# A change to a kernel

A Trainium2 kernel in raw Bass. Each change is traced through the code before it is run; then its result is given, and at the end why.

## The inputs

From the reference program:

~~~python
kernel_name = 'mk_macaron_d1_jaxref_r4_28c420'
~~~

The reference program's inputs, by name, type and shape:

~~~text
L0_attn_x: float32 [1, 4096, 256]
L0_attn_Wk: float32 [256, 256]
L0_attn_Wq: float32 [256, 256]
L0_attn_Wv: float32 [256, 256]
L0_attn_Wo: float32 [256, 256]
L0_attn_bo: float32 [256]
L0_attn_kln_g: float32 [16]
L0_attn_kln_b: float32 [16]
L0_attn_qln_g: float32 [16]
L0_attn_qln_b: float32 [16]
L0_ffn_base_W: float32 [256, 256]
L0_ffn_base_b: float32 [256]
L0_ffn_shared_A: float32 [16, 256]
L0_ffn_shared_B: float32 [256, 16]
L0_ffn_routed_A: float32 [6, 16, 256]
L0_ffn_routed_B: float32 [6, 256, 16]
L0_ffn_router_W: float32 [6, 256]
L0_ffn_router_b: float32 [6]
~~~

## The kernel

This version passes the check below. Parts that the changes do not touch are left out, as marked.

~~~python
import concourse.bass as bass
from concourse import mybir
from contextlib import ExitStack
F32 = mybir.dt.float32
F32R = mybir.dt.float32r
BF16 = mybir.dt.bfloat16
I32 = mybir.dt.int32
ALU = mybir.AluOpType
ACTF = mybir.ActivationFunctionType
AX = mybir.AxisListType
class Program:
    def __init__(self, nc, ctx):
        self.nc, self.ctx = nc, ctx
        self.queues = {"pe": [], "dve": [], "act": [], "pool": [], "sp": []}
        self.sems, self.counts, self.owner = {}, {}, {}
        self.waited = {e: {} for e in self.queues}
    def bump(self, name, by, eng):
        if name not in self.sems:
            self.sems[name] = self.ctx.enter_context(self.nc.semaphore(name))
            self.counts[name] = 0
            self.owner[name] = eng
        assert self.owner[name] == eng, name
        self.counts[name] += by
        return (name, self.counts[name])
    def wait(self, eng, *marks):
        for mark in marks:
            if mark is None:
                continue
            name, value = mark
            if self.waited[eng].get(name, 0) >= value:
                continue
            self.waited[eng][name] = value
            sem = self.sems[name]
            self.queues[eng].append(lambda e, sem=sem, value=value: e.wait_ge(sem, value))
    def do(self, eng, issue, after=(), says=None, by=1):
        self.wait(eng, *after)
        if says is None:
            self.queues[eng].append(issue)
            return None
        mark = self.bump(says, by, eng)
        sem = self.sems[says]
        self.queues[eng].append(lambda e: issue(e).then_inc(sem, by))
        return mark
    def dma(self, eng, out, in_, says, after=()):
        return self.do(eng, lambda e: e.dma_start(out, in_), after, says, 16)
    def only_if_zero(self, eng, flag):
        self.queues[eng].append(("if_zero", flag))
        self.saved = dict(self.saved) if hasattr(self, "saved") else {}
        self.saved[eng] = dict(self.waited[eng])
    def end_if(self, eng):
        self.queues[eng].append(("end", None))
        self.waited[eng] = self.saved[eng]
    def emit(self, eng, e):
        guard = None
        for item in self.queues[eng]:
            if isinstance(item, tuple):
                if item[0] == "if_zero":
                    flag = e.value_load(item[1], min_val=0, max_val=1)
                    guard = e.If(flag == 0)
                    guard.__enter__()
                else:
                    guard.__exit__(None, None, None)
            else:
                item(e)
def build(nc, ap, out, always_general=False):
    T, D = 4096, 256
    P = 128
    NT = T // P
    NH, HS = 16, 16
    NE, R = 6, 16
    NR = (NE + 1) * R
    NA = NR + NE
    EPS = 1e-5
    GT = 4
    CH = 512
    NC = T // CH
    TC = CH // P
    PARTS = 3
    Q_PARTS = [0, 0, 1, 1, 0, 2]
    K_PARTS = [0, 1, 0, 1, 2, 0]
    KR = len(Q_PARTS) * HS
    KS = KR + PARTS
    VO = HS
    VL = HS + 1
    VW = PARTS * VL
    UB = 3
    UW = UB * CH
    NEG = -1e30
    SAFE = 60.0
    SCALE = float(D) ** -0.25
    ctx = ExitStack()
    with ctx:
        pr = Program(nc, ctx)
        def sb(name, shape, dt=F32):
            return ctx.enter_context(nc.sbuf_tensor(name, shape, dt))
        def dram(name, shape, dt):
            return nc.dram_tensor(name, shape, dt, kind="Internal").ap()
        parts_d = dram("parts_d", [PARTS, 4, P, T], BF16)
        shift_d = dram("shift_d", [NH, PARTS, T], BF16)
        x = sb("x", [P, NT, D])
        wide = sb("wide", [P, 2, T])
        xnT = wide
        wide_b = wide[:, :, :].rearrange("p a t -> p (a t)").bitcast(BF16)
        ops = wide_b.rearrange("p (s a t) -> p s a t", s=2, a=2)
        ring = sb("ring", [P, 3 * UW])
        probs = ring[:, 0:3 * UW].rearrange("p (s c) -> p s c", s=3)
        rest = sb("rest", [P, 3, UW], BF16)
        HB = 120
        h_all = ring[:, 0:NT * HB].rearrange("p (n c) -> p n c", n=NT)
        big = sb("big", [P, NT * NH * VL])
        o_all = big[:, :].rearrange("p (n h c) -> p n h c", n=NT, h=NH)
        stage = big[:, 0:2 * PARTS * 4 * CH // 2].bitcast(BF16).rearrange(
            "p (s r b t) -> p s r b t", s=2, r=PARTS, b=4)
        vhi_f = sb("vhi", [P, NT * NH * VW], BF16)
        vhi = vhi_f[:, :].rearrange("p (n h c) -> p n h c", n=NT, h=NH)
        ident = sb("ident", [P, P])
# ... lines 117 to 125 left out
        WB = 2 * PARTS * 4 * CH // 2
        qkT = big[:, WB:WB + 4 * D].rearrange("p (a d) -> p a d", a=2)
        vT = big[:, WB + 4 * D:WB + 6 * D].rearrange("p (a d) -> p a d", a=2)
# ... lines 129 to 131 left out
        bo = sb("bo", [P, D])
        gb = sb("gb", [P, 4])
        gbr = sb("gbr", [1, 4, HS])
        bound = sb("bound", [1, 16])
        flag = sb("flag", [1, 1], I32)
        st = sb("st", [P, NT, 6])
        mv = sb("mv", [P, NT, 2])
        rstd = sb("rstd", [P, NT])
        mix = sb("mix", [P, 2 * D + 2 * GT * NE * NE])
        xn = mix[:, 0:2 * D].rearrange("p (s d) -> p s d", s=2)
        gt, eq = (mix[:, 2 * D + i * GT * NE * NE:2 * D + (i + 1) * GT * NE * NE].rearrange(
            "p (n e f) -> p n e f", n=GT, e=NE) for i in range(2))
        lg = sb("lg", [P, GT, NE])
        ex = sb("ex", [P, GT, NE])
        r3 = sb("r3", [P, 4, GT])
        rank = sb("rank", [P, GT, NE])
        wt = sb("wt", [P, NT, NE + 1])
        hw = sb("hw", [P, 2, NR + 1])
        hT = sb("hT", [NR + 1, 2, P])
        sq = ring[:, 0:2 * CH].rearrange("p (s c) -> p s c", s=2)
        qn = ring[:, 2 * CH:4 * CH].rearrange("p (s c) -> p s c", s=2)
        qT = ring[:, 4 * CH:6 * CH].rearrange("p (s c) -> p s c", s=2)
        qr = ring[:, 6 * CH:8 * CH].rearrange("p (s c) -> p s c", s=2)
        vr = ring[:, 8 * CH:9 * CH].rearrange("p (s c) -> p s c", s=2)
        ss = sb("ss", [P, 2, 2 * NH])
        den = sb("den", [P, NT, NH])
# ... lines 158 to 163 left out
        mT = sb("mT", [PARTS * NT, P], BF16)
        ps = ctx.enter_context(nc.psum_tensor("ps", [P, 8 * CH], F32))
        def bank(b, n=1):
            return ps[:, b * CH:(b + n) * CH]
        bank_free = [None] * 8
        def mm(o, lhsT, rhs, start, stop, after=(), says=None):
            return pr.do("pe", lambda e: e.matmul(o, lhsT, rhs, start=start, stop=stop, skip_group_check=True), after, says)
        def tr(o, in_, idn, after=(), says=None):
            return pr.do("pe", lambda e: e.transpose(o, in_, idn), after, says)
        def act(o, in_, f, after=(), says=None, bias=0.0, scale=1.0):
            if f == ACTF.Copy:
                return pr.do("act", lambda e: e.activation(o, in_, f), after, says)
            return pr.do("act", lambda e: e.activation(o, in_, f, bias=bias, scale=scale), after, says)
        def tt(eng, o, a, b, op, after=(), says=None):
            return pr.do(eng, lambda e: e.tensor_tensor(o, a, b, op), after, says)
        def tsc(eng, o, a, s1, s2, op0, op1, after=(), says=None):
            if s2 is None:
                return pr.do(eng, lambda e: e.tensor_scalar(o, a, s1, None, op0), after, says)
            return pr.do(eng, lambda e: e.tensor_scalar(o, a, s1, s2, op0, op1), after, says)
        def stt(o, a, s, b, op0, op1, after=(), says=None):
            return pr.do("dve", lambda e: e.scalar_tensor_tensor(out=o, in0=a, scalar=s, in1=b, op0=op0, op1=op1), after, says)
        def red(o, a, op, after=(), says=None, absolute=False):
            if absolute:
                return pr.do("dve", lambda e: e.tensor_reduce(o, a, AX.X, op, apply_absolute_value=True), after, says)
            return pr.do("dve", lambda e: e.tensor_reduce(o, a, AX.X, op), after, says)
        def recip(o, a, after=(), says=None):
            return pr.do("dve", lambda e: e.reciprocal(o, a), after, says)
        def copy(eng, o, a, after=(), says=None):
            return pr.do(eng, lambda e: e.tensor_copy(o, a), after, says)
        def memset(eng, o, v, after=(), says=None):
            return pr.do(eng, lambda e: e.memset(o, v), after, says)
        def select(o, pattern, cm, base, op, fill, after=(), says=None):
            return pr.do("pool", lambda e: e.affine_select(out=o, in_=o, compare_op=op, fill=fill, base=base,
                                                           pattern=pattern, channel_multiplier=cm), after, says)
# ... lines 198 to 210 left out
        const_ok = memset("pool", mT[:, :], 0.0, says="const")
        x_v = ap["x"][0].rearrange("(n p) d -> p n d", p=P)
        LT = 4
# ... lines 214 to 217 left out
        A_RAW, B_RAW = 1, 2
# ... lines 219 to 221 left out
        raw_b = wraw[:, B_RAW, :, 0:NR]
        pr.dma("act", raw_a[0:R, :], ap["shared_A"], "w_a")
        pr.dma("act", raw_a[R:NR, :], ap["routed_A"].rearrange("e r d -> (e r) d"), "w_a")
        w_a = pr.dma("act", raw_a[NR:NA, :], ap["router_W"], "w_a")
        pr.dma("act", raw_b[:, :, 0:R], ap["shared_B"].rearrange("(b p) r -> p b r", p=P), "w_b")
        for e_ in range(NE):
            w_b = pr.dma("act", raw_b[:, :, R + e_ * R:R + (e_ + 1) * R],
                         ap["routed_B"][e_].rearrange("(b p) r -> p b r", p=P), "w_b")
        w_bias = pr.dma("act", bT[NR:NR + 1, :], ap["base_b"].rearrange("(a n) -> a n", a=1), "w_bias")
        pr.dma("act", rb[:, :], ap["router_b"].partition_broadcast(P), "w_vec")
        w_vec = pr.dma("act", bo[:, :], ap["bo"].partition_broadcast(P), "w_vec")
        for i, name in enumerate(["qln_g", "qln_b", "kln_g", "kln_b"]):
            for h in range(P // HS):
                pr.dma("sp", gb[h * HS:(h + 1) * HS, i:i + 1], ap[name].rearrange("(a n) -> a n", n=1), "gb_in")
            gb_in = pr.dma("sp", gbr[:, i, :], ap[name].rearrange("(a n) -> a n", a=1), "gb_in")
        shift_zero = None
        for h in range(NH):
            shift_zero = pr.dma("sp", shift_d[h].rearrange("r (n t) -> (r n) t", t=P), mT[:, :], "shift_in", [const_ok])
        sc = pr.do("dve", lambda e: e.tensor_scalar_mul(gb[:, :], gb[:, :], SCALE), [gb_in], "bnd")
        red(bound[:, 0:4].unsqueeze(2), gbr[:, :, :], ALU.max, [gb_in], "bnd", absolute=True)
        b1 = red(bound[:, 0:4].unsqueeze(2), gbr[:, :, :], ALU.max, [("bnd", pr.counts["bnd"])], "bnd", absolute=True)
        b2 = tt("dve", gbr[:, :, :], gbr[:, :, :], gbr[:, :, :], ALU.mult, [b1], "bnd")
        b3 = red(bound[:, 4:8].unsqueeze(2), gbr[:, :, :], ALU.add, [b2], "bnd")
        b4 = act(bound[:, 8:12], bound[:, 4:8], ACTF.Sqrt, [b3], "bnd_sqrt")
        bv = bound[:, :].rearrange("a (k b c) -> a k b c", k=4, c=2)
        b5 = stt(bound[:, 12:14], bv[:, 0, :, 0], float(HS) ** 0.5, bv[:, 2, :, 1], ALU.mult, ALU.add, [b4], "bnd")
        b6 = tt("dve", bound[:, 14:15], bound[:, 12:13], bound[:, 13:14], ALU.mult, [b5], "bnd")
        limit = -1.0 if always_general else SAFE
        b7 = tsc("dve", bound[:, 15:16], bound[:, 14:15], SCALE * SCALE, limit, ALU.mult, ALU.is_le, [b6], "bnd")
        flag_ok = copy("dve", flag[:, :], bound[:, 15:16], [b7], "bnd")
        bank_turn = [0]
        def transpose_in(dst, src, rows, after, n_cols=P):
            b = bank_turn[0] % 4
            bank_turn[0] += 1
            t = tr(bank(b)[0:n_cols, 0:rows], src, ident[0:rows, 0:rows], list(after) + [bank_free[b]], "w_tr")
            bank_free[b] = copy("dve", dst, bank(b)[0:n_cols, 0:rows], [t], "w_cp")
            return bank_free[b]
        for ob in range(2):
            for ib in range(2):
                transpose_in(baseT[:, ib, ob * P:(ob + 1) * P], wraw[:, 0, ob, ib * P:(ib + 1) * P], P, [w_base, const_ok])
        for ib in range(2):
            transpose_in(aT[:, ib, :], raw_a[0:NA, ib * P:(ib + 1) * P], NA, [w_a])
        for ob in range(2):
            ffn_w = transpose_in(bT[0:NR, ob * P:(ob + 1) * P], raw_b[:, ob, :], P, [w_b], NR)
        pe_done = ("w_tr", pr.counts["w_tr"])
        def load_weight(slot, name, free, reload):
            return pr.dma("act", wraw[:, slot, :, :], half(ap[name]), f"w_in_{name}", [free])
        wq_in = load_weight(0, "Wq", pe_done, True)
        wk_in = load_weight(1, "Wk", pe_done, True)
        wv_in = load_weight(2, "Wv", pe_done, True)
        def attention_weights():
            for slot, dst, off, ready in ((0, qkT, 0, wq_in), (1, qkT, D, wk_in), (2, vT, 0, wv_in)):
                for ob in range(2):
                    for ib in range(2):
                        m = transpose_in(dst[:, ib, off + ob * P:off + (ob + 1) * P],
                                         wraw[:, slot, ob, ib * P:(ib + 1) * P], P, [ready])
            used = ("w_tr", pr.counts["w_tr"])
            wo_in = load_weight(0, "Wo", used, True)
            for ob in range(2):
                for ib in range(2):
                    m = transpose_in(woT[:, ib, ob * P:(ob + 1) * P], wraw[:, 0, ob, ib * P:(ib + 1) * P], P, [wo_in])
            a1 = red(wmean[:, :, :].rearrange("p a (h c) -> p (a h) c", c=1), qkT[:, :, :].rearrange("p a (h c) -> p (a h) c", c=HS), ALU.add, [m], "w_mean")
            a2 = pr.do("dve", lambda e: e.tensor_scalar_mul(wmean[:, :, :], wmean[:, :, :], 1.0 / HS), [a1], "w_mean")
            for ib in range(2):
                a3 = tt("dve", qkT[:, ib, :].rearrange("p (h c) -> p h c", c=HS), qkT[:, ib, :].rearrange("p (h c) -> p h c", c=HS),
                        wmean[:, ib, :].unsqueeze(2).broadcast_to([P, 2 * NH, HS]), ALU.subtract, [a2], "w_mean")
            return a3
        def skewed(items, stages):
            for t in range(len(items) + len(stages) - 1):
                for k in reversed(range(len(stages))):
                    if 0 <= t - k < len(items):
                        stages[k](items[t - k])
                yield
        def together(*streams):
            streams = [q for q in streams if q is not None]
            while streams:
                for q in list(streams):
                    try:
                        next(q)
                    except StopIteration:
                        streams.remove(q)
        NG = NT // GT
        group = lambda g: list(range(g * GT, (g + 1) * GT))
        rstd_ok = {}
        def stats(g, ready):
            n0, n1 = g * GT, (g + 1) * GT
            for n in range(n0, n1):
                s = pr.do("dve", lambda e, n=n: e.bn_stats(st[:, n, :], x[:, n, :]), [ready(n)], "ln_st")
                yield
            for n in range(n0, n1):
                s2 = pr.do("dve", lambda e, n=n: e.bn_aggr(mv[:, n, :], st[:, n, :]), [s], "ln_st")
            s3 = act(rstd[:, n0:n1], mv[:, n0:n1, 1], ACTF.Sqrt, [s2], "ln_sqrt", bias=eps[:, :])
            yield
            rstd_ok[g] = recip(rstd[:, n0:n1], rstd[:, n0:n1], [s3], "ln_r")
        xn_free = [None, None]
        xn_ok, xnT_ok = {}, {}
        def scale_tile(n):
            s = n % 2
            xn_ok[n] = tsc("dve", xn[:, s, :], x[:, n, :], mv[:, n, 0:1], rstd[:, n:n + 1], ALU.subtract, ALU.mult,
                           [rstd_ok[n // GT], xn_free[s]], "xn")
        def turn_tile(n):
            s = n % 2
            for ib in range(2):
                t = tr(bank(s)[:, ib * P:(ib + 1) * P], xn[:, s, ib * P:(ib + 1) * P], ident[:, :], [xn_ok[n], bank_free[s]], "xn_tr")
            xn_free[s] = t
            xnT_ok[n] = bank_free[s] = act(xnT[:, :, n * P:(n + 1) * P], bank(s)[:, 0:2 * P].rearrange("p (a t) -> p a t", a=2),
                                           ACTF.Copy, [t], "xnT")
        out_v = out[0].rearrange("(n p) d -> p n d", p=P)
        def feed_forward(ready, after_weights, final, before=None):
            done = {}
            h_ok, wts, hw_ok, hT_ok = {}, {}, {}, {}
            hw_free, hT_free = [None, None], [None, None]
            def inner_a(n):
                for ib in range(2):
                    m = mm(bank(2)[:, 0:NA], xnT[:, ib, n * P:(n + 1) * P], aT[:, ib, :], ib == 0, ib == 1,
                           [xnT_ok[n], after_weights, bank_free[2]], "ff_a")
                h_ok[n] = bank_free[2] = act(h_all[:, n, 0:NA], bank(2)[:, 0:NA], ACTF.Copy, [m], "ff_h")
# ... lines 339 to 367 left out
            def weigh(n):
                s = n % 2
                hw_ok[n] = tt("dve", hw[:, s, 0:NR].rearrange("p (e r) -> p e r", r=R), h_all[:, n, 0:NR].rearrange("p (e r) -> p e r", r=R),
                              wt[:, n, :].unsqueeze(2).broadcast_to([P, NE + 1, R]), ALU.mult, [wts[n // GT], hw_free[s]], "ff_w")
            def turn_inner(n):
                s = n % 2
                hw_free[s] = t = tr(bank(3)[0:NR + 1, 0:P], hw[:, s, :], ident[:, :], [hw_ok[n], bank_free[3]], "ff_tr")
                hT_ok[n] = bank_free[3] = act(hT[:, s, :], bank(3)[0:NR + 1, 0:P], ACTF.Copy, [t, hT_free[s]], "ff_hT")
            def outer(n):
                s = n % 2
                b = 4 + s
                mm(bank(b)[:, 0:D], xnT[:, 0, n * P:(n + 1) * P], baseT[:, 0, :], True, False, [bank_free[b]])
                mm(bank(b)[:, 0:D], xnT[:, 1, n * P:(n + 1) * P], baseT[:, 1, :], False, False)
                m = hT_free[s] = mm(bank(b)[:, 0:D], hT[:, s, :], bT[:, :], False, True, [hT_ok[n], w_bias], "ff_o")
                done[n] = bank_free[b] = stt(x[:, n, :], bank(b)[:, 0:D], 0.5, x[:, n, :], ALU.mult, ALU.add, [m], "ff_x")
                if final and n % 2 == 1:
                    pr.dma("sp", out_v[:, n - 1:n + 1, :], x[:, n - 1:n + 1, :], "out", [done[n]])
            lag = 0 if before is None else 1
            for t in range(NG + 3 + lag):
                part = lambda g, make: make(g) if 0 <= g < NG else None
                together(part(t - 3 - lag, lambda g: skewed(group(g), [weigh, turn_inner, outer])),
                         part(t - 2 - lag, route),
                         part(t - 1 - lag, lambda g: skewed(group(g), [scale_tile, turn_tile, inner_a])),
                         part(t - lag, lambda g: stats(g, ready)),
                         part(t, before) if before is not None else None)
            return done
        x1 = feed_forward(lambda n: x_in[n // LT], ffn_w, False)
        w_centred = attention_weights()
        weights_used = ("w_tr", pr.counts["w_tr"])
        memset("pool", vhi[:, :, :, VO:VO + 1], 1.0, [weights_used], "v_ones")
        for r_ in range(1, PARTS):
            v_ones = memset("pool", vhi[:, :, :, r_ * VL + HS:(r_ + 1) * VL], 0.0, [], "v_ones")
        stage_free = [None, None]
        sq_f, qn_f, qT_f, qr_f, vr_f, ss_f = ([None, None] for _ in range(6))
        ss_ok, qn_ok, qT_ok, qr_ok, vr_ok = {}, {}, {}, {}, {}
        heads = lambda t_: t_.rearrange("p (h c) -> p h c", c=HS)
        def project_qkv(n):
            s = n % 2
            b = 2 + s
            for ib in range(2):
                m = mm(bank(b), xnT[:, ib, n * P:(n + 1) * P], qkT[:, ib, :], ib == 0, ib == 1, [xnT_ok[n], w_centred, bank_free[b]], "qk")
            for ib in range(2):
                mv_ = mm(bank(4 + s)[:, 0:D], xnT[:, ib, n * P:(n + 1) * P], vT[:, ib, :], ib == 0, ib == 1, [bank_free[4 + s]], "v")
            a = act(sq[:, s, :], bank(b), ACTF.Square, [m, sq_f[s]], "qk_sq")
            ss_ok[n] = sq_f[s] = red(ss[:, s, :].unsqueeze(2), heads(sq[:, s, :]), ALU.add, [a, ss_f[s]], "qk_ss")
            v0 = heads(bank(4 + s)[:, 0:D])
            a = act(vhi[:, n, :, 0:HS], v0, ACTF.Copy, [mv_, v_ones], "vcut_a")
            vr_ok[n] = bank_free[4 + s] = tt("dve", heads(vr[:, s, :]), v0, vhi[:, n, :, 0:HS], ALU.subtract, [a, vr_f[s]], "vcut_d")
        def scale_heads(n):
            s = n % 2
            b = 2 + s
            a = act(ss[:, s, :], ss[:, s, :], ACTF.Sqrt, [ss_ok[n]], "qk_rt", bias=eps[:, :], scale=1.0 / HS)
            a = recip(ss[:, s, :], ss[:, s, :], [a], "qk_ss")
            qn_ok[n] = bank_free[b] = ss_f[s] = tt("dve", heads(qn[:, s, :]), heads(bank(b)), ss[:, s, :].unsqueeze(2).broadcast_to([P, 2 * NH, HS]),
                                                   ALU.mult, [a, qn_f[s]], "qk_n")
        def turn_heads(n):
            s = n % 2
            b = 6 + s
            for k in range(4):
                t = tr(bank(b)[:, k * P:(k + 1) * P], qn[:, s, k * P:(k + 1) * P], ident[:, :], [qn_ok[n], bank_free[b]], "qk_tr")
            qn_f[s] = t
            tsc("dve", qT[:, s, 0:2 * P], bank(b)[:, 0:2 * P], gb[:, 0:1], gb[:, 1:2], ALU.mult, ALU.add, [t, qT_f[s], sc], "qk_T")
            qT_ok[n] = bank_free[b] = tsc("dve", qT[:, s, 2 * P:], bank(b)[:, 2 * P:], gb[:, 2:3], gb[:, 3:4], ALU.mult, ALU.add, [t], "qk_T")
            a = act(vhi[:, n, :, VL:VL + HS], heads(vr[:, s, :]), ACTF.Copy, [vr_ok[n]], "vcut_a")
            vr_f[s] = tt("pool", vhi[:, n, :, 2 * VL:2 * VL + HS], heads(vr[:, s, :]), vhi[:, n, :, VL:VL + HS], ALU.subtract, [a], "vcut_p")
        def staged(n, i):
            return stage[:, (n // TC) % 2, i, :, (n % TC) * P:(n % TC + 1) * P]
        def cut_first(n):
            s = n % 2
            full = qT[:, s, :].rearrange("p (b t) -> p b t", b=4)
            left = qr[:, s, :].rearrange("p (b t) -> p b t", b=4)
            a = act(staged(n, 0), full, ACTF.Copy, [qT_ok[n], stage_free[(n // TC) % 2]], "cut_a")
            qr_ok[n] = qT_f[s] = tt("pool", left, full, staged(n, 0), ALU.subtract, [a, qr_f[s]], "cut_p")
        def cut_rest(n):
            s, sg = n % 2, (n // TC) % 2
            left = qr[:, s, :].rearrange("p (b t) -> p b t", b=4)
            a = act(staged(n, 1), left, ACTF.Copy, [qr_ok[n]], "cut_a")
            a = qr_f[s] = tt("pool", staged(n, 2), left, staged(n, 1), ALU.subtract, [a], "cut_p")
            if n % TC == TC - 1:
                c0 = (n // TC) * CH
                for i in range(PARTS):
                    stage_free[sg] = pr.dma("sp", parts_d[i, :, :, c0:c0 + CH].rearrange("b p t -> p b t"), stage[:, sg, i, :, :],
                                            f"parts{sg}", [a])
        qkv = skewed(list(range(NT)), [scale_tile, turn_tile, project_qkv, scale_heads, turn_heads, cut_first, cut_rest])
        def all_stats():
            for g in range(1, NG):
                for _ in stats(g, lambda n: x1[n]):
                    yield
        for _ in stats(0, lambda n: x1[n]):
            pass
        ahead = all_stats()
        for _ in range(3):
            next(ahead)
        together(ahead, ahead, qkv)
        a = ("vcut_p", pr.counts["vcut_p"])
        v_done = a
        x2_ready = [pr.do("pool", lambda e, n=n: e.tensor_tensor(x[:, n, :], x[:, n, :], bo[:, :], ALU.add), [x1[n], rstd_ok[NG - 1], w_vec, xn_free[0], xn_free[1]], "x_bo") for n in range(NT)]
        prep_pe = [("qk", pr.counts["qk"]), ("v", pr.counts["v"])]
        parts_all = [stage_free[0], stage_free[1]]
        def load_operands(h, slot, rows, sem, after):
            blk, row = h // 8, (h % 8) * HS
            for i, (a_, b_) in enumerate(zip(Q_PARTS, K_PARTS)):
                pr.dma("sp", ops[i * HS:(i + 1) * HS, slot, 0, :], parts_d[a_, blk, row:row + HS, :], sem, after)
                mk = pr.dma("sp", ops[i * HS:(i + 1) * HS, slot, 1, :], parts_d[b_, 2 + blk, row:row + HS, :], sem, after)
            if rows == KS:
                mk = pr.dma("sp", ops[KR:KS, slot, 0, :], shift_d[h], sem, after)
            return mk
        engines = ["pe", "dve", "sp"]
        for e_ in engines:
            pr.wait(e_, flag_ok)
            pr.only_if_zero(e_, flag[0:1, 0:1])
        slot_free = [None, None]
        reg_free = [[bank_free[i] for i in range(4)], [bank_free[i] for i in range(4, 8)]]
        turn = 0
        mT_free = shift_zero
        mp_free = None
        for h in range(NH):
            s = h % 2
            ready = load_operands(h, s, KR, f"gen_in{s}", parts_all + prep_pe + [slot_free[s]])
            last = None
            for n in range(NT):
                width = (n + 1) * P
                for k, j0 in enumerate(range(0, width, 4 * CH)):
                    w = min(4 * CH, width - j0)
                    region = bank(4 * (turn % 2), 4)
                    for c0 in range(0, w, CH):
                        cw = min(CH, w - c0)
                        diag = j0 + c0 + cw == width
                        m = mm(region[:, c0:c0 + cw], ops[0:KR, s, 0, n * P:(n + 1) * P], ops[0:KR, s, 1, j0 + c0:j0 + c0 + cw],
                               True, not diag, [ready] + reg_free[turn % 2], None if diag else "gen_mm")
                        if diag:
                            m = mm(region[:, c0 + cw - P:c0 + cw], identb[:, :], maskN[:, :], False, True, [], "gen_mm")
# ... lines 500 to 507 left out
            a = copy("dve", mparts[:, 0, :], mres[:, 0, :], [a], "gen_v")
            a = tt("dve", mres[:, 1, :], mres[:, 0, :], mparts[:, 0, :], ALU.subtract, [a], "gen_v")
            a = copy("dve", mparts[:, 1, :], mres[:, 1, :], [a], "gen_v")
            a = tt("dve", mparts[:, 2, :], mres[:, 1, :], mparts[:, 1, :], ALU.subtract, [a], "gen_v")
            mp_free = a
            b = 4 * (turn % 2)
            t = tr(bank(b)[0:PARTS * NT, 0:P // 2].bitcast(BF16), mparts[:, :, :].rearrange("p r n -> p (r n)"), identb[:, :],
                   [a] + reg_free[turn % 2], "gen_tr")
            a = copy("dve", mT[:, :], bank(b)[0:PARTS * NT, 0:P // 2].bitcast(BF16), [t, mT_free], "gen_v")
            reg_free[turn % 2] = [a]
            turn += 1
            mT_free = pr.dma("sp", shift_d[h].rearrange("r (n t) -> (r n) t", t=P), mT[:, :], "gen_out", [a])
        pr.wait("sp", mT_free)
        pr.wait("pe", *reg_free[0], *reg_free[1])
        gen_last_mm = None
        for e_ in engines:
            pr.end_if(e_)
        units, banks = [], []
        chunk_last = {}
        for h in range(NH):
            for c in range(NC):
                base = TC * c
                rows = [[(j, 0, CH, 0)] for j in range(base + 1)]
                rows.append([(base + 1, P, CH - P, 0), (base + 3, 3 * P, P, CH - P)])
                rows.append([(base + 2, 2 * P, 2 * P, 0)])
                for r_ in rows:
                    banks.append([(h, c) + q for q in r_])
        for i in range(0, len(banks), UB):
            units.append([(q[:5] + (k * CH + q[5],)) for k, bk in enumerate(banks[i:i + UB]) for q in bk])
        seq_last = {}
        for u, un in enumerate(units):
            for i, q in enumerate(un):
                seq_last[(q[0], q[1])] = (u, i)
        ones_rows = memset("dve", ops[KR:KS, :, 1, :], 1.0, [("xnT", pr.counts["xnT"])] + prep_pe, "ones")
        op_ready = {}
        op_free = [prep_pe, prep_pe]
        def fetch(h):
            op_ready[h] = load_operands(h, h % 2, KS, f"op_in{h % 2}", parts_all + [shift_zero] + list(op_free[h % 2]))
        for h in range(2):
            fetch(h)
        unit_free = [[bank_free[i] for i in range(3)], [bank_free[i] for i in range(3, 6)]]
        acc_free = [bank_free[6], bank_free[7]]
        s_done, e_done, r_done, pv_done = {}, {}, {}, {}
        fetched = 2
        probs_h = ring[:, 0:3 * UW].bitcast(BF16).rearrange("p (s c two) -> p s c two", s=3, two=2)
        def scores(u):
            for i, (h, c, j, c0, w, col) in enumerate(units[u]):
                o = bank(3 * (u % 2), UB)[:, col:col + w]
                diag = j >= TC * c
                last_in = i == len(units[u]) - 1
                q0 = c * CH + c0
                m = mm(o, ops[0:KS, h % 2, 1, j * P:(j + 1) * P], ops[0:KS, h % 2, 0, q0:q0 + w],
                       col % CH == 0, not diag, [op_ready[h], ones_rows] + unit_free[u % 2], None if diag or not last_in else "s")
                if diag:
                    m = mm(o[:, 0:P], identb[:, :], maskT[:, :], False, True, [], "s" if last_in else None)
            s_done[u] = m
        def segments(u):
            segs = []
            for (_, _, _, _, w, col) in units[u]:
                if segs and segs[-1][1] == col:
                    segs[-1][1] = col + w
                else:
                    segs.append([col, col + w])
            return segs
        def exps(u):
            for a, b in segments(u):
                e_done[u] = act(probs[:, u % 3, a:b], bank(3 * (u % 2), UB)[:, a:b], ACTF.Exp,
                                [s_done[u], pv_done.get(u - 3)], "exp")
            unit_free[u % 2] = [e_done[u]]
        def rests(u):
            for a, b in segments(u):
                r_done[u] = tt("dve", rest[:, u % 3, a:b], probs[:, u % 3, a:b], probs_h[:, u % 3, a:b, 1], ALU.subtract,
                               [e_done[u], pv_done.get(u - 3)], "rest")
        n_chunk = [0]
        chunk_of = {}
        pending = []
        def finish_chunk(h, c, acc, complete):
            parts = bank(6 + acc)[:, 0:TC * VW].rearrange("p (k r c) -> p k c r", k=TC, r=PARTS)
            acc_free[acc] = pr.do("dve", lambda e: e.tensor_reduce(
                o_all[:, TC * c:TC * (c + 1), h, :].unsqueeze(3), parts, AX.X, ALU.add), [complete], "o_cp")
        def values(u):
            for i, (h, c, j, c0, w, col) in enumerate(units[u]):
                first = j == 0
                if first:
                    chunk_of[(h, c)] = n_chunk[0] % 2
                    n_chunk[0] += 1
                    while pending and pending[0][2] == chunk_of[(h, c)]:
                        finish_chunk(*pending.pop(0))
                acc = chunk_of[(h, c)]
                last = seq_last[(h, c)] == (u, i)
                for k in range(w // P):
                    tile = c0 // P + k
                    o = bank(6 + acc)[:, tile * VW:(tile + 1) * VW]
                    cols = slice(col + k * P, col + (k + 1) * P)
                    ends = k == w // P - 1
                    mm(o, probs_h[:, u % 3, cols, 1], vhi[:, j, h, :], first and k == 0, False,
                       [r_done[u], acc_free[acc] if first else None])
                    m = mm(o, rest[:, u % 3, cols], vhi[:, j, h, :], False, last and ends, [],
                           "pv" if ends and (last or i == len(units[u]) - 1) else None)
                if last:
                    pending.append((h, c, acc, m))
                    if c == NC - 1:
                        op_free[h % 2] = [s_done[u]] if u + 1 not in s_done else [s_done[u + 1]]
                        if h + 2 < NH:
                            fetch(h + 2)
            pv_done[u] = m
        NU = len(units)
        scores(0)
# ... lines 616 to 625 left out
        while pending:
            finish_chunk(*pending.pop(0))
        o_done = ("o_cp", pr.counts["o_cp"])
        for b in range(8):
            bank_free[b] = e_done[NU - 1] if b < 6 else acc_free[b - 6]
        x2, at_ok, atT_ok = {}, {}, {}
        at_f, atT_f = [None, None], [None, None]
        den_ok = recip(den[:, :, :], o_all[:, :, :, VO], [o_done], "o_n")
        def over_sum(n):
            s = n % 2
            at_ok[n] = tt("dve", heads(at[:, s, :]), o_all[:, n, :, 0:HS],
                          den[:, n, :].unsqueeze(2).broadcast_to([P, NH, HS]), ALU.mult, [den_ok, at_f[s]], "o_n")
        def turn_out(n):
            s = n % 2
            for ib in range(2):
                t = tr(bank(6)[:, ib * P:(ib + 1) * P], at[:, s, ib * P:(ib + 1) * P], ident[:, :], [at_ok[n], bank_free[6]], "o_tr")
            at_f[s] = t
            atT_ok[n] = bank_free[6] = act(atT[:, s, :, :], bank(6)[:, 0:2 * P].rearrange("p (a t) -> p a t", a=2), ACTF.Copy, [t, atT_f[s]], "o_T")
        def project_out(n):
            s = n % 2
            for ib in range(2):
                m = mm(bank(7)[:, 0:D], atT[:, s, ib, :], woT[:, ib, :], ib == 0, ib == 1, [atT_ok[n], bank_free[7]], "o_p")
            atT_f[s] = m
            x2[n] = bank_free[7] = tt("dve", x[:, n, :], bank(7)[:, 0:D], x[:, n, :], ALU.add, [m, x2_ready[n]], "o_x")
        feed_forward(lambda n: x2[n], ffn_w, True, before=lambda g: skewed(group(g), [over_sum, turn_out, project_out]))
        pr.wait("sp", ("out", pr.counts["out"]))
        block = ctx.enter_context(nc.Block())
        @block.sync
        def _(e):
            pr.emit("sp", e)
        @block.gpsimd
        def _(e):
            pr.emit("pool", e)
        @block.scalar
        def _(e):
            pr.emit("act", e)
        @block.vector
        def _(e):
            pr.emit("dve", e)
        @block.tensor
        def _(e):
            pr.emit("pe", e)
INPUTS = {
# ... lines 669 to 673 left out
def kernel(**inputs):
# ... lines 675 to 679 left out
    for name, short in INPUTS.items():
        a = np.ascontiguousarray(inputs[name])
        arrays[f"in_{short}"] = a
        aps[short] = nc.dram_tensor(f"in_{short}", a.shape, mybir.dt.from_np(a.dtype), kind="ExternalInput").ap()
    shape = tuple(inputs["L0_attn_x"].shape)
    out = nc.dram_tensor("out_x", shape, F32, kind="ExternalOutput").ap()
# ... lines 686 to 689 left out
~~~

## The check

Each version is built for the chip and then run in the instruction-level simulator with its race detector on. The run must end, and the outputs must be finite and agree with the reference within bounds. A version can fail by a data race, a semaphore race, a deadlock, NaN or inf, wrong values, a read of memory that it has not written, or a refusal by the build. The simulator fills memory that was never written with NaN and refuses most reads of bytes that still belong to an earlier tile. The race detector takes semaphore waits and drains, with what follows from them, as order. Queue order serves between TensorE's matmuls and transposes, except in the row-tile case below; on another engine it does not order a compute instruction's write after an earlier compute instruction's read, whatever the distance. It also counts as data races, when nothing orders them, two engines on one PSUM bank and 32-partition quadrant, reads included; two matmuls from different row tiles of one tiling mode into one bank and quadrant; and two Pool instructions in which different Q7 cores both read or both write the same 16 partitions, the cores being counted from each operand's start partition. A wait on an engine's compute instruction covers its earlier compute instructions. Most reads of SBUF or PSUM bytes last written under another tensor's name are refused, padding included.

## Change 1, to the kernel above

~~~diff
--- before.py
+++ after.py
@@ -141,6 +141,7 @@
         xn = mix[:, 0:2 * D].rearrange("p (s d) -> p s d", s=2)
         gt, eq = (mix[:, 2 * D + i * GT * NE * NE:2 * D + (i + 1) * GT * NE * NE].rearrange(
             "p (n e f) -> p n e f", n=GT, e=NE) for i in range(2))
+        xt = sb("xt", [P, 2, 2, P])
         lg = sb("lg", [P, GT, NE])
         ex = sb("ex", [P, GT, NE])
         r3 = sb("r3", [P, 4, GT])
@@ -230,25 +231,6 @@
         w_bias = pr.dma("act", bT[NR:NR + 1, :], ap["base_b"].rearrange("(a n) -> a n", a=1), "w_bias")
         pr.dma("act", rb[:, :], ap["router_b"].partition_broadcast(P), "w_vec")
         w_vec = pr.dma("act", bo[:, :], ap["bo"].partition_broadcast(P), "w_vec")
-        for i, name in enumerate(["qln_g", "qln_b", "kln_g", "kln_b"]):
-            for h in range(P // HS):
-                pr.dma("sp", gb[h * HS:(h + 1) * HS, i:i + 1], ap[name].rearrange("(a n) -> a n", n=1), "gb_in")
-            gb_in = pr.dma("sp", gbr[:, i, :], ap[name].rearrange("(a n) -> a n", a=1), "gb_in")
-        shift_zero = None
-        for h in range(NH):
-            shift_zero = pr.dma("sp", shift_d[h].rearrange("r (n t) -> (r n) t", t=P), mT[:, :], "shift_in", [const_ok])
-        sc = pr.do("dve", lambda e: e.tensor_scalar_mul(gb[:, :], gb[:, :], SCALE), [gb_in], "bnd")
-        red(bound[:, 0:4].unsqueeze(2), gbr[:, :, :], ALU.max, [gb_in], "bnd", absolute=True)
-        b1 = red(bound[:, 0:4].unsqueeze(2), gbr[:, :, :], ALU.max, [("bnd", pr.counts["bnd"])], "bnd", absolute=True)
-        b2 = tt("dve", gbr[:, :, :], gbr[:, :, :], gbr[:, :, :], ALU.mult, [b1], "bnd")
-        b3 = red(bound[:, 4:8].unsqueeze(2), gbr[:, :, :], ALU.add, [b2], "bnd")
-        b4 = act(bound[:, 8:12], bound[:, 4:8], ACTF.Sqrt, [b3], "bnd_sqrt")
-        bv = bound[:, :].rearrange("a (k b c) -> a k b c", k=4, c=2)
-        b5 = stt(bound[:, 12:14], bv[:, 0, :, 0], float(HS) ** 0.5, bv[:, 2, :, 1], ALU.mult, ALU.add, [b4], "bnd")
-        b6 = tt("dve", bound[:, 14:15], bound[:, 12:13], bound[:, 13:14], ALU.mult, [b5], "bnd")
-        limit = -1.0 if always_general else SAFE
-        b7 = tsc("dve", bound[:, 15:16], bound[:, 14:15], SCALE * SCALE, limit, ALU.mult, ALU.is_le, [b6], "bnd")
-        flag_ok = copy("dve", flag[:, :], bound[:, 15:16], [b7], "bnd")
         bank_turn = [0]
         def transpose_in(dst, src, rows, after, n_cols=P):
             b = bank_turn[0] % 4
@@ -314,7 +296,7 @@
             yield
             rstd_ok[g] = recip(rstd[:, n0:n1], rstd[:, n0:n1], [s3], "ln_r")
         xn_free = [None, None]
-        xn_ok, xnT_ok = {}, {}
+        xn_ok, xnT_ok, xt_free = {}, {}, [None, None]
         def scale_tile(n):
             s = n % 2
             xn_ok[n] = tsc("dve", xn[:, s, :], x[:, n, :], mv[:, n, 0:1], rstd[:, n:n + 1], ALU.subtract, ALU.mult,
@@ -391,23 +373,69 @@
                          part(t - lag, lambda g: stats(g, ready)),
                          part(t, before) if before is not None else None)
             return done
+        for i, name in enumerate(["qln_g", "qln_b", "kln_g", "kln_b"]):
+            for h in range(P // HS):
+                pr.dma("sp", gb[h * HS:(h + 1) * HS, i:i + 1], ap[name].rearrange("(a n) -> a n", n=1), "gb_in")
+            gb_in = pr.dma("sp", gbr[:, i, :], ap[name].rearrange("(a n) -> a n", a=1), "gb_in")
+        shift_zero = None
+        for h in range(NH):
+            shift_zero = pr.dma("sp", shift_d[h].rearrange("r (n t) -> (r n) t", t=P), mT[:, :], "shift_in", [const_ok])
         x1 = feed_forward(lambda n: x_in[n // LT], ffn_w, False)
+        sc = pr.do("dve", lambda e: e.tensor_scalar_mul(gb[:, :], gb[:, :], SCALE), [gb_in], "bnd")
+        red(bound[:, 0:4].unsqueeze(2), gbr[:, :, :], ALU.max, [gb_in], "bnd", absolute=True)
+        b1 = red(bound[:, 0:4].unsqueeze(2), gbr[:, :, :], ALU.max, [("bnd", pr.counts["bnd"])], "bnd", absolute=True)
+        b2 = tt("dve", gbr[:, :, :], gbr[:, :, :], gbr[:, :, :], ALU.mult, [b1], "bnd")
+        b3 = red(bound[:, 4:8].unsqueeze(2), gbr[:, :, :], ALU.add, [b2], "bnd")
+        b4 = act(bound[:, 8:12], bound[:, 4:8], ACTF.Sqrt, [b3], "bnd_sqrt")
+        bv = bound[:, :].rearrange("a (k b c) -> a k b c", k=4, c=2)
+        b5 = stt(bound[:, 12:14], bv[:, 0, :, 0], float(HS) ** 0.5, bv[:, 2, :, 1], ALU.mult, ALU.add, [b4], "bnd")
+        b6 = tt("dve", bound[:, 14:15], bound[:, 12:13], bound[:, 13:14], ALU.mult, [b5], "bnd")
+        limit = -1.0 if always_general else SAFE
+        b7 = tsc("dve", bound[:, 15:16], bound[:, 14:15], SCALE * SCALE, limit, ALU.mult, ALU.is_le, [b6], "bnd")
+        flag_ok = copy("dve", flag[:, :], bound[:, 15:16], [b7], "bnd")
         w_centred = attention_weights()
         weights_used = ("w_tr", pr.counts["w_tr"])
         memset("pool", vhi[:, :, :, VO:VO + 1], 1.0, [weights_used], "v_ones")
         for r_ in range(1, PARTS):
             v_ones = memset("pool", vhi[:, :, :, r_ * VL + HS:(r_ + 1) * VL], 0.0, [], "v_ones")
+        def load_operands(h, sem, after, shift=True, t0=0, t1=T):
+            slot, blk, row = h % 2, h // 8, (h % 8) * HS
+            for i, (a_, b_) in enumerate(zip(Q_PARTS, K_PARTS)):
+                pr.dma("sp", ops[i * HS:(i + 1) * HS, slot, 0, t0:t1], parts_d[a_, blk, row:row + HS, t0:t1], sem, after)
+                mk = pr.dma("sp", ops[i * HS:(i + 1) * HS, slot, 1, t0:t1], parts_d[b_, 2 + blk, row:row + HS, t0:t1], sem, after)
+            if shift:
+                mk = pr.dma("sp", ops[KR:KS, slot, 0, t0:t1], shift_d[h][:, t0:t1], sem, after)
+            return mk
+        ff_pe = ("ff_o", pr.counts["ff_o"])
+        ones_rows = memset("dve", ops[KR:KS, :, 1, :], 1.0, [ff_pe], "ones")
+        op_ready = {}
+        parts_ok = {}
+        BLOCKS = {0: 1, 1: 4}
+        def fetch_first(c):
+            for h, k in BLOCKS.items():
+                if c % k == k - 1:
+                    mk = load_operands(h, f"op_first{h}_{c // k}", [parts_ok[i] for i in range(c - k + 1, c + 1)] + [ff_pe, shift_zero],
+                                       t0=(c - k + 1) * CH, t1=(c + 1) * CH)
+                    for i in range(c - k + 1, c + 1):
+                        op_ready[(h, i)] = mk
         stage_free = [None, None]
         sq_f, qn_f, qT_f, qr_f, vr_f, ss_f = ([None, None] for _ in range(6))
-        ss_ok, qn_ok, qT_ok, qr_ok, vr_ok = {}, {}, {}, {}, {}
+        ss_ok, qn_ok, qT_ok, qr_ok, vr_ok, v_ok = {}, {}, {}, {}, {}, {}
         heads = lambda t_: t_.rearrange("p (h c) -> p h c", c=HS)
+        def turn_tile_small(n):
+            s = n % 2
+            for ib in range(2):
+                t = tr(bank(s)[:, ib * P:(ib + 1) * P], xn[:, s, ib * P:(ib + 1) * P], ident[:, :], [xn_ok[n], bank_free[s]], "xn_tr")
+            xn_free[s] = t
+            xnT_ok[n] = bank_free[s] = act(xt[:, s, :, :], bank(s)[:, 0:2 * P].rearrange("p (a t) -> p a t", a=2),
+                                           ACTF.Copy, [t, xt_free[s]], "xnT")
         def project_qkv(n):
             s = n % 2
             b = 2 + s
             for ib in range(2):
-                m = mm(bank(b), xnT[:, ib, n * P:(n + 1) * P], qkT[:, ib, :], ib == 0, ib == 1, [xnT_ok[n], w_centred, bank_free[b]], "qk")
+                m = mm(bank(b), xt[:, s, ib, :], qkT[:, ib, :], ib == 0, ib == 1, [xnT_ok[n], w_centred, bank_free[b]], "qk")
             for ib in range(2):
-                mv_ = mm(bank(4 + s)[:, 0:D], xnT[:, ib, n * P:(n + 1) * P], vT[:, ib, :], ib == 0, ib == 1, [bank_free[4 + s]], "v")
+                mv_ = xt_free[s] = mm(bank(4 + s)[:, 0:D], xt[:, s, ib, :], vT[:, ib, :], ib == 0, ib == 1, [bank_free[4 + s]], "v")
             a = act(sq[:, s, :], bank(b), ACTF.Square, [m, sq_f[s]], "qk_sq")
             ss_ok[n] = sq_f[s] = red(ss[:, s, :].unsqueeze(2), heads(sq[:, s, :]), ALU.add, [a, ss_f[s]], "qk_ss")
             v0 = heads(bank(4 + s)[:, 0:D])
@@ -429,7 +457,7 @@
             tsc("dve", qT[:, s, 0:2 * P], bank(b)[:, 0:2 * P], gb[:, 0:1], gb[:, 1:2], ALU.mult, ALU.add, [t, qT_f[s], sc], "qk_T")
             qT_ok[n] = bank_free[b] = tsc("dve", qT[:, s, 2 * P:], bank(b)[:, 2 * P:], gb[:, 2:3], gb[:, 3:4], ALU.mult, ALU.add, [t], "qk_T")
             a = act(vhi[:, n, :, VL:VL + HS], heads(vr[:, s, :]), ACTF.Copy, [vr_ok[n]], "vcut_a")
-            vr_f[s] = tt("pool", vhi[:, n, :, 2 * VL:2 * VL + HS], heads(vr[:, s, :]), vhi[:, n, :, VL:VL + HS], ALU.subtract, [a], "vcut_p")
+            v_ok[n] = vr_f[s] = tt("pool", vhi[:, n, :, 2 * VL:2 * VL + HS], heads(vr[:, s, :]), vhi[:, n, :, VL:VL + HS], ALU.subtract, [a], "vcut_p")
         def staged(n, i):
             return stage[:, (n // TC) % 2, i, :, (n % TC) * P:(n % TC + 1) * P]
         def cut_first(n):
@@ -446,9 +474,11 @@
             if n % TC == TC - 1:
                 c0 = (n // TC) * CH
                 for i in range(PARTS):
-                    stage_free[sg] = pr.dma("sp", parts_d[i, :, :, c0:c0 + CH].rearrange("b p t -> p b t"), stage[:, sg, i, :, :],
+                    parts_ok[n // TC] = stage_free[sg] = pr.dma("sp", parts_d[i, :, :, c0:c0 + CH].rearrange("b p t -> p b t"), stage[:, sg, i, :, :],
                                             f"parts{sg}", [a])
-        qkv = skewed(list(range(NT)), [scale_tile, turn_tile, project_qkv, scale_heads, turn_heads, cut_first, cut_rest])
+                if n // TC >= 1:
+                    fetch_first(n // TC - 1)
+        qkv = skewed(list(range(NT)), [scale_tile, turn_tile_small, project_qkv, scale_heads, turn_heads, cut_first, cut_rest])
         def all_stats():
             for g in range(1, NG):
                 for _ in stats(g, lambda n: x1[n]):
@@ -459,31 +489,25 @@
         for _ in range(3):
             next(ahead)
         together(ahead, ahead, qkv)
+        fetch_first(NC - 1)
         a = ("vcut_p", pr.counts["vcut_p"])
         v_done = a
         x2_ready = [pr.do("pool", lambda e, n=n: e.tensor_tensor(x[:, n, :], x[:, n, :], bo[:, :], ALU.add), [x1[n], rstd_ok[NG - 1], w_vec, xn_free[0], xn_free[1]], "x_bo") for n in range(NT)]
         prep_pe = [("qk", pr.counts["qk"]), ("v", pr.counts["v"])]
         parts_all = [stage_free[0], stage_free[1]]
-        def load_operands(h, slot, rows, sem, after):
-            blk, row = h // 8, (h % 8) * HS
-            for i, (a_, b_) in enumerate(zip(Q_PARTS, K_PARTS)):
-                pr.dma("sp", ops[i * HS:(i + 1) * HS, slot, 0, :], parts_d[a_, blk, row:row + HS, :], sem, after)
-                mk = pr.dma("sp", ops[i * HS:(i + 1) * HS, slot, 1, :], parts_d[b_, 2 + blk, row:row + HS, :], sem, after)
-            if rows == KS:
-                mk = pr.dma("sp", ops[KR:KS, slot, 0, :], shift_d[h], sem, after)
-            return mk
         engines = ["pe", "dve", "sp"]
         for e_ in engines:
             pr.wait(e_, flag_ok)
             pr.only_if_zero(e_, flag[0:1, 0:1])
         slot_free = [None, None]
+        first_ok = [op_ready[q] for q in sorted(op_ready)]
         reg_free = [[bank_free[i] for i in range(4)], [bank_free[i] for i in range(4, 8)]]
         turn = 0
         mT_free = shift_zero
         mp_free = None
         for h in range(NH):
             s = h % 2
-            ready = load_operands(h, s, KR, f"gen_in{s}", parts_all + prep_pe + [slot_free[s]])
+            ready = load_operands(h, f"gen_in{s}", parts_all + prep_pe + first_ok + [slot_free[s]], shift=False)
             last = None
             for n in range(NT):
                 width = (n + 1) * P
@@ -517,7 +541,8 @@
             reg_free[turn % 2] = [a]
             turn += 1
             mT_free = pr.dma("sp", shift_d[h].rearrange("r (n t) -> (r n) t", t=P), mT[:, :], "gen_out", [a])
-        pr.wait("sp", mT_free)
+        for h in range(2):
+            pr.wait("pe", load_operands(h, f"gen_in{h}", [slot_free[h], mT_free]))
         pr.wait("pe", *reg_free[0], *reg_free[1])
         gen_last_mm = None
         for e_ in engines:
@@ -538,13 +563,11 @@
         for u, un in enumerate(units):
             for i, q in enumerate(un):
                 seq_last[(q[0], q[1])] = (u, i)
-        ones_rows = memset("dve", ops[KR:KS, :, 1, :], 1.0, [("xnT", pr.counts["xnT"])] + prep_pe, "ones")
-        op_ready = {}
-        op_free = [prep_pe, prep_pe]
+        op_free = [None, None]
         def fetch(h):
-            op_ready[h] = load_operands(h, h % 2, KS, f"op_in{h % 2}", parts_all + [shift_zero] + list(op_free[h % 2]))
-        for h in range(2):
-            fetch(h)
+            for c in range(NC):
+                op_ready[(h, c)] = None
+            op_ready[(h, 0)] = load_operands(h, f"op_in{h % 2}", parts_all + [shift_zero] + list(op_free[h % 2]))
         unit_free = [[bank_free[i] for i in range(3)], [bank_free[i] for i in range(3, 6)]]
         acc_free = [bank_free[6], bank_free[7]]
         s_done, e_done, r_done, pv_done = {}, {}, {}, {}
@@ -557,7 +580,7 @@
                 last_in = i == len(units[u]) - 1
                 q0 = c * CH + c0
                 m = mm(o, ops[0:KS, h % 2, 1, j * P:(j + 1) * P], ops[0:KS, h % 2, 0, q0:q0 + w],
-                       col % CH == 0, not diag, [op_ready[h], ones_rows] + unit_free[u % 2], None if diag or not last_in else "s")
+                       col % CH == 0, not diag, [op_ready[(h, c)], ones_rows] + unit_free[u % 2], None if diag or not last_in else "s")
                 if diag:
                     m = mm(o[:, 0:P], identb[:, :], maskT[:, :], False, True, [], "s" if last_in else None)
             s_done[u] = m
@@ -601,7 +624,7 @@
                     cols = slice(col + k * P, col + (k + 1) * P)
                     ends = k == w // P - 1
                     mm(o, probs_h[:, u % 3, cols, 1], vhi[:, j, h, :], first and k == 0, False,
-                       [r_done[u], acc_free[acc] if first else None])
+                       [r_done[u], v_ok[j], acc_free[acc] if first else None])
                     m = mm(o, rest[:, u % 3, cols], vhi[:, j, h, :], False, last and ends, [],
                            "pv" if ends and (last or i == len(units[u]) - 1) else None)
                 if last:
@@ -630,11 +653,14 @@
             bank_free[b] = e_done[NU - 1] if b < 6 else acc_free[b - 6]
         x2, at_ok, atT_ok = {}, {}, {}
         at_f, atT_f = [None, None], [None, None]
-        den_ok = recip(den[:, :, :], o_all[:, :, :, VO], [o_done], "o_n")
+        den_ok = {}
         def over_sum(n):
             s = n % 2
+            g = n // GT
+            if g not in den_ok:
+                den_ok[g] = recip(den[:, g * GT:(g + 1) * GT, :], o_all[:, g * GT:(g + 1) * GT, :, VO], [o_done], "o_n")
             at_ok[n] = tt("dve", heads(at[:, s, :]), o_all[:, n, :, 0:HS],
-                          den[:, n, :].unsqueeze(2).broadcast_to([P, NH, HS]), ALU.mult, [den_ok, at_f[s]], "o_n")
+                          den[:, n, :].unsqueeze(2).broadcast_to([P, NH, HS]), ALU.mult, [den_ok[g], at_f[s]], "o_n")
         def turn_out(n):
             s = n % 2
             for ib in range(2):
~~~

### Trace

1. Hunks in order.
   - New SBUF tensor `xt` [P,2,2,P] F32, 2 KiB per partition.
   - The `gb`/`gbr`/`shift_d` DMAs and the `bound` chain move. The DMAs are now queued just before the first `feed_forward`, the arithmetic just after it.
   - `xt_free` is added. `load_operands` moves up and gains a column range and `shift`.
   - `ones_rows` moves ahead of QKV and waits `ff_pe`.
   - `fetch_first` loads head 0 chunk by chunk and head 1 in blocks of four chunks, under semaphores `op_first{h}_{c//k}`.
   - QKV uses `turn_tile_small` and `xt` in place of `xnT`. `v_ok` and `parts_ok` are recorded.
   - The general branch adds `first_ok` and a reload of heads 0 and 1 at its end.
   - The old `ones_rows` and the fetches of heads 0 and 1 are removed. `scores` waits `op_ready[(h, c)]` and `values` waits `v_ok[j]`.
   - `den_ok` becomes one reciprocal per group of four tiles.

2. Moved bound chain. `sc` waits `gb_in`, whose final count covers all the `gb` and `gbr` loads on that semaphore. `flag_ok` is still marked before the three engines wait on it. The `shift_d` stores still wait `const_ok`. Closed by `[gb_in]` and `[const_ok]`.

3. `xt`. For tile 0, slot 0 is written by ACT after the transposes and read by `project_qkv`, which waits `xnT_ok[n]`. Tile 2 reuses the slot and waits `xt_free[0]`, the V matmul of tile 0, which PE runs after the QK matmuls. Tile 31 uses slot 1 in the same way. Closed by `[t, xt_free[s]]`. The 2 KiB of space cannot be added to a total, since several allocations are left out.

4. Can the operands overwrite `wide` too early? `ops` is a view of `wide`, whose readers are now only the feed-forward matmuls. `ff_pe` is the count of `ff_o` after the first feed-forward, and a wait on it covers the earlier PE instructions, including `ff_a`. PE itself waited on the ACT writes. The ones go to partitions 96 to 98, plane a=1; the loads fill 0 to 95, plus 96 to 98 in plane a=0. No overlap, and bytes 0 to 98 are all written before the matmuls read them. Closed by `ff_pe`.

5. Do the shared `parts` counts let a load through early? Chunk c stores three DMAs, 48 counts, on `parts{c%2}`. `fetch_first(2)` is queued after chunk 3's stores and waits `parts0` at 96; chunk 4's stores, which also raise `parts0`, come later on the sp queue. `fetch_first(3)` for head 1 asks for chunks 0 to 3, and its `parts0` value of 96 has already been met, so `waited` drops it. The last call, c=7, follows all stores and needs final counts. The Trainium skill warns that two DMAs in flight on one semaphore can fill a wait, but here the wait precedes the next issue on that semaphore. Each `op_first` semaphore gets 13 DMAs and is awaited at 208. Closed.

6. General branch. The first two loads wait every `op_first` mark through `first_ok`. The ending reload waits `slot_free[h]` and `mT_free` on sp, and PE waits both `gen_in` marks before leaving. Nothing is found in the printed lines.

7. The removed waits. Before, `op_ready[0]` waited `parts_all + prep_pe`, so `scores(0)`, the exps behind it, and everything after stood behind the last cut and the last store of `stage`. Now unit 0 needs only `op_ready[(0, 0)]`. Among the memory shared across that boundary were `ring` (QKV scratch against `probs`) and, in `big`, `stage` against `o_all`.

8. `ring`. `UW` = 1536, so `probs` slot 2 is floats 3072 to 4607. `qr` is 3072 to 4095, and its slot 1 is 3584 to 4095. Tile 31 has s = 1, so `cut_rest(31)` on Pool reads 3584 to 4095 in `tt("pool", staged(n, 2), left, ...)`, after ACT reads them too. Head 0 has 3 banks for chunk 0 and 7 for chunk 1, so unit 2 holds chunk 1's banks 3, 4 and 5, all 1536 columns full. `exps(2)` therefore writes 3584 to 4095.

9. Is `exps(2)` ordered after that Pool read? It waits `[s_done[u], pv_done.get(u - 3)]`, and `pv_done.get(-1)` is None. `scores(2)` waits `op_ready[(0, 1)]`, which needs the stores of chunk 1, and `unit_free`, an earlier exp. `values` waits at most `v_ok[j]`, a `vcut_p` mark queued on Pool before `cut_rest(31)`. ACT's latest wait on Pool is `qr_ok[31]` from `cut_first(31)`. That covers `qT`, `vr` and tile 30's `qr` reads, but `cut_rest(31)` comes later on Pool. Its `cut_p` mark is awaited only by sp, for chunk 7's stores. No printed chain leads from there to `exps(2)`. ACT's own read of the same bytes by `cut_a` is likewise not ordered before the ACT write by queue order.

10. `big`. `stage` occupies floats 0 to 6143, slot 0 being 0 to 3071. `o_all` for n, h starts at n·272 + h·17. `finish_chunk(0, 0)` writes tiles 0 to 3, for example floats 0 to 16, on DVE. It waits `complete`, the last `pv` of chunk 0. Chunk 6's stores read `stage` slot 0 by DMA. Their completion is awaited by sp before `op_first0_6`, which PE awaits when chunk 6's scores run, while `finish_chunk(0, 0)` is queued at the latest when chunk 2 starts. Its chain reaches only loads issued before chunk 6's stores. So a DMA read and a DVE write of the same bytes are unordered as well. Formerly `parts_all` closed this.

11. Could lines 616 to 625 hold a wait? They are unseen and unchanged. In the earlier version `op_ready[0]` carried this order, so the printed lines show none left.

12. Remaining places. `v_ok[j]` covers the values' operands, including the cuts before it. The grouped `recip` waits `o_done`, and `over_sum` waits `den_ok[g]`. The second feed-forward writes `wide` in ACT after a PE transpose that follows all scores. These close.

13. Ranking. Deadlock is not indicated, since every `fetch_first` wait names an earlier store or the earlier matmul of `ff_pe`. Values may well come out right in time. The unordered accesses of steps 9 and 10 exist on every schedule as missing order, and the detector takes waits as order. The one in `ring` comes first, at unit 2. The unformed space total leaves a smaller chance of a refused build. The forecast is a data race.

Verdict before the run: it fails with a data race (chance of passing: 6 in 100).

### Result

The version failed with a data race.

~~~text
RaceCondition: Single-core race (core 0)
WRITE(ring) without proper synchronization with prior op READ(ring) which is Pool instruction #118, but this WRITE is only synchronized with Pool instructions through #117.
Prior Instruction I-1063 :  PL TensorTensor wait:S[cut_a]>=64 out=[dt.bfloat16@big_set+10624:[[17408, 128], [512, 4], [1, 128]]] in=[dt.float32@ring_set+3584:[[4608, 128], [1, 512]], dt.bfloat16@big_set+8576:[[17408, 128], [512, 4], [1, 128]]] op=AluOpType.subtract  update:S[cut_p]++1
Current Instruction I-1886 : ACT Activation wait:S[s]>=3 out=[dt.float32@ring_set+3072:[[4608, 128], [1, 1536]]] in=[dt.float32@ps_set:[[4096, 128], [1, 1536]], 0, 1, 0] func=ActivationFunctionType.Exp  update:S[exp]++1
~~~

## Trying a fix

Steps 8 and 9 found the reported fault: I-1063 is `cut_rest(31)` on Pool, and I-1886 is `exps(2)`. Step 10's `stage` against `o_all` slip is mended too. Unit 2 needs the last `cut_p`; `finish_chunk` needs `parts_all`. Earlier units may still start early.

~~~diff
--- before.py
+++ after.py
@@ -571,5 +571,5 @@
         unit_free = [[bank_free[i] for i in range(3)], [bank_free[i] for i in range(3, 6)]]
         acc_free = [bank_free[6], bank_free[7]]
-        s_done, e_done, r_done, pv_done = {}, {}, {}, {}
+        s_done, e_done, r_done, pv_done = {}, {}, {}, {-1: ("cut_p", pr.counts["cut_p"])}
         fetched = 2
         probs_h = ring[:, 0:3 * UW].bitcast(BF16).rearrange("p (s c two) -> p s c two", s=3, two=2)
@@ -608,5 +608,5 @@
             parts = bank(6 + acc)[:, 0:TC * VW].rearrange("p (k r c) -> p k c r", k=TC, r=PARTS)
             acc_free[acc] = pr.do("dve", lambda e: e.tensor_reduce(
-                o_all[:, TC * c:TC * (c + 1), h, :].unsqueeze(3), parts, AX.X, ALU.add), [complete], "o_cp")
+                o_all[:, TC * c:TC * (c + 1), h, :].unsqueeze(3), parts, AX.X, ALU.add), [complete] + parts_all, "o_cp")
         def values(u):
             for i, (h, c, j, c0, w, col) in enumerate(units[u]):
~~~

`pv_done.get(-1)` now makes `exps(2)` wait for `cut_p` at its final count, which covers Pool's read and, through `cut_a`, ACT's own. The first `finish_chunk` waits for both final `parts` counts, so every read of `stage` has ended. The awaited work is queued earlier and needs none of the waiters, so no deadlock is expected, and no space is added. A hidden race resting on left-out lines is the remaining risk; a pass is likely. Chance of passing: 85 in 100.

The patched version passed the check.

The pass confirms that the two edits together close the reported race, in the simulator only, since the patched version was not run on a chip. The seed at -1 cures it with real order for unit 2, and its repeat in `rests(2)` adds nothing. It gives up the overlap of `exps(2)` with the last cut, and of the first `finish_chunk` with the last stores. No run tested the `parts_all` hunk alone.

## Why change 1 failed

The deciding rule comes from the check: waits make order, and a wait on one Pool instruction says nothing about the next. Before the change, `op_ready[0]` waited `parts_all`, whose stores waited the final `cut_p`, so no score and no exp could precede the last cut.

A chip could be harmed too: the Trainium skill's page "Trainium Architecture — The Big Picture" calls unsynchronised access to one memory a real hazard. Pool could then cut exponentials into part 2 of the staged operand.

The trace in hindsight. The forecast was right. Steps 8 and 9 decided it.

Step 7, "Now unit 0 needs only `op_ready[(0, 0)]`": the matmul also waits `ones_rows` and `unit_free[0]`. Step 4, "whose readers are now only the feed-forward matmuls": this holds for its use as `xnT`, but `scores` also reads these bytes, as `ops`. Step 4, "bytes 0 to 98 are all written": 0 to 98 are partitions, not bytes. Step 9 is right that queue order does not cover ACT's own read by `cut_a`, but it does not draw what follows from the wait it names: `scores(2)` waits `unit_free[0]`, likely `e_done[0]`, an exp behind that `cut_a` on ACT. The read is then covered; the calling order is in left-out lines.

Step 10's second fault, `stage` against `o_all`, is not in the message, and no run showed it. Steps 10 and 11 lean on the left-out driver lines; the result settles step 11's doubt for `ring`.

To carry over. When a whole-buffer wait is split into per-chunk waits so that a later phase can start early, list every scratch buffer the two phases share and check that the earlier phase's reads and writes of each are still ordered, by a wait, an explicit drain or a chain of them (between TensorE's matmuls and transposes queue order serves, row tiles apart), before the new phase's writes to the same bytes.
